# Six-sublayer transformer: softmax attention, linear attention, four mixture-of-experts feed-forward sublayers

A Trainium2 kernel in raw Bass, and a series of changes to it. Each change is traced through the code, then its result is given.

The kernel runs the six entries of SUBLAYERS over 4096 tokens kept in X, with one program per engine and semaphores written out by hand. Each expert sublayer scatters token rows to BUF, streams 39 tiles of 256 rows or 16 tiles of 640 rows through a ring of RING slots, scatters the results to YK and combines them into X. Softmax attention projects and rotates queries and keys, splits each into three BF16 parts, stores them in QKD and reloads them stacked into QS and KS, so that one matmul sums all nine part products and the negated row maximum. Expert buffers and attention buffers are carved over the same arena, so sublayers reuse bytes. Within a sublayer, counts such as s_h, s_y, s_yc, s_yo, s_qd and s_comb order every reuse of a slot.

## The inputs

The reference program's inputs, by name, type and shape:

~~~text
L0_attn_x: float32 [8, 512, 128]
L0_attn_Wq: float32 [128, 128]
L0_attn_bq: float32 [128]
L0_attn_Wk: float32 [128, 128]
L0_attn_bk: float32 [128]
L0_attn_Wv: float32 [128, 128]
L0_attn_bv: float32 [128]
L0_attn_Wo: float32 [128, 128]
L0_attn_bo: float32 [128]
L0_ffn_W1: float32 [8, 128, 512]
L0_ffn_b1: float32 [8, 512]
L0_ffn_W2: float32 [8, 512, 128]
L0_ffn_b2: float32 [8, 128]
L0_ffn_Wr: float32 [128, 8]
L0_ffn_br: float32 [8]
L1_attn_Wq: float32 [128, 128]
L1_attn_Wk: float32 [128, 128]
L1_attn_Wv: float32 [128, 128]
L1_attn_Wo: float32 [128, 128]
L1_ffn_router_w: float32 [16, 128]
L1_ffn_router_b: float32 [16]
L1_ffn_w1: float32 [16, 128, 512]
L1_ffn_b1: float32 [16, 512]
L1_ffn_w2: float32 [16, 512, 128]
L1_ffn_b2: float32 [16, 128]
~~~

## The kernel

This version passes the check below. Parts that the changes do not touch are left out, as marked.

~~~python
from contextlib import ExitStack
import concourse.bass as bass
import numpy as np
from concourse import mybir
ALU = mybir.AluOpType
ACT = mybir.ActivationFunctionType
F32 = mybir.dt.float32
BF16 = mybir.dt.bfloat16
I32 = mybir.dt.int32
U32 = mybir.dt.uint32
AX_X = mybir.AxisListType.X
P = 128
D = 128
BATCHES, SEQ = 8, 512
TOKENS = BATCHES * SEQ
NT = TOKENS // P
GT = SEQ // P
NG = NT // GT
HEADS = 16
HD = D // HEADS
DFF = 512
FC = DFF // P
LN_EPS = 1e-5
CAPACITY = -(-5 * TOKENS * 2 // (4 * 16))
E0, S0 = 8, 2
E1, S1 = 16, CAPACITY // P
MOE = [dict(E=E0, S=S0, tiles=TOKENS * 2 // (S0 * P) + E0 - 1), dict(E=E1, S=S1, tiles=E1)]
assert CAPACITY == S1 * P
SLOTS = max(m["tiles"] * m["S"] * P for m in MOE)
PAIRS = 2 * TOKENS
ROW = D + 1
TAG = 65536.0
NEG = -3.0e38
WROW = FC * P + FC * D + FC + D
FFN0, ATTN, FFN1, LINATTN = range(4)
SUBLAYERS = [FFN0, ATTN, FFN0, FFN1, LINATTN, FFN1]
PARTS = 3
QK_ROWS = PARTS * PARTS * HD
STACK = 96
M_ROW = QK_ROWS
RING = 3
def constant_layout():
    at, out = 0, {}
    for name, n in [("ident", P), ("before", P), ("ones", P), ("tokid", NT), ("eoff", NT * E1),
                    ("keep", E1 * NT), ("jtab", E0 * 16), ("tiletab", MOE[0]["tiles"] * E0),
                    ("trash", SLOTS // P), ("blockmask", D), ("headmask", HEADS),
                    ("rope_c", SEQ), ("rope_s", SEQ)]:
        out[name] = (at, n)
        at += n
    return out, at
def constants():
    lay, n = constant_layout()
    c = np.zeros((P, n), np.float32)
    def put(name, v):
        a, w = lay[name]
        c[:, a:a + w] = np.broadcast_to(v, (P, w))
    p = np.arange(P)
    put("ident", np.eye(P))
    put("before", p[:, None] < p[None, :])
    put("ones", 1.0)
    put("tokid", np.arange(NT)[None, :] * P + p[:, None])
    put("eoff", np.tile(np.arange(E1) - 64.0, NT)[None, :])
    put("keep", np.tile(np.arange(NT) != 0, E1)[None, :])
    put("jtab", np.tile(np.arange(16) * S0 * P, E0)[None, :])
    put("tiletab", np.repeat(np.arange(MOE[0]["tiles"]), E0)[None, :])
    put("trash", PAIRS + np.arange(SLOTS // P)[None, :] * P + p[:, None])
    put("blockmask", (p[:, None] // HD) == (p[None, :] // HD))
    put("headmask", (p[:, None] // HD) == np.arange(HEADS)[None, :])
    inv = (1.0 / 10000.0 ** (np.arange(0, HD, 2) / HD)).astype(np.float32)
    ang = (np.arange(SEQ, dtype=np.float32)[:, None] * inv[None, :]).astype(np.float32).astype(np.float64)
    dim = p % HD
    ang = ang[:, dim % (HD // 2)].T
    put("rope_c", np.cos(ang))
    put("rope_s", np.sin(ang) * np.where(dim < HD // 2, -1.0, 1.0)[:, None])
    return c
WEIGHTS = [("wq", D), ("wqr", D), ("wk", D), ("wkr", D), ("wv", D), ("wo", D),
           ("lq", D), ("lkv", 2 * D), ("lo", D), ("r0", E0), ("r1", E1),
           ("bq", 1), ("bqr", 1), ("bk", 1), ("bkr", 1), ("bv", D), ("bo", D),
           ("rb0", GT * E0), ("rb1", GT * E1)]
def weight_layout():
    at, out = 0, {}
    for name, n in WEIGHTS:
        out[name] = (at, n)
        at += n
    return out, at
def build(nc, x_in, cst_in, w_in, ex0_in, ex1_in, out):
    CL, CN = constant_layout()
    WL, WN = weight_layout()
    ex_in = [ex0_in, ex1_in]
    ctx = ExitStack()
    with ctx:
        def sb(name, shape, dt=F32):
            return ctx.enter_context(nc.sbuf_tensor(name, shape, dt))
        def sem(name):
            return ctx.enter_context(nc.semaphore(name))
        X = sb("X", [P, NT, D])
        CST = sb("CST", [P, CN])
        WT = sb("WT", [P, WN])
        BST = sb("BST", [P, NT, 6])
        LN = sb("LN", [P, 12, NT])
        MEAN, RSTD = LN[:, 0, :], LN[:, 1, :]
        XS = sb("XS", [P, 2, GT, D])
        XT = sb("XT", [P, 2, SEQ])
        PS = ctx.enter_context(nc.psum_tensor("PS", [P, 8 * 512], F32))
        def bank(n, a=0, b=512):
            return PS[:, 512 * n + a:512 * n + b]
        def cst(name):
            a, n = CL[name]
            return CST[:, a:a + n]
        def wt(name):
            a, n = WL[name]
            return WT[:, a:a + n]
        ident = cst("ident")
        ARENA = 162 * 256
        arena = sb("arena", [P, ARENA])
        class Carver:
            def __init__(self):
                self.at = 0
# ... lines 119 to 133 left out
        XR = cv([2, NT, ROW])
        LG = cv([NT, E1])
        RT = [cv([NT, E1]) for _ in range(6)]
        MB = cv([NT, E1], BF16)
        R1 = cv([20, NT])
        SLOT = cv([2, NT], U32)
        GATE = cv([2, NT])
        RE = cv([8, E0])
        ETF = cv([MOE[0]["tiles"]])
        ET = cv([MOE[0]["tiles"]], I32)
        TT = cv([MOE[0]["tiles"], E0])
        JT = cv([E0, 16])
        WE = cv([RING, WROW])
        XP = cv([RING, S1, ROW])
        XPT = cv([RING, S1 * P])
        HT = cv([RING, FC, S1 * P])
        YS = cv([RING, S1, D])
        IDF = cv([RING, 3, S1])
        ID = cv([RING, S1], U32)
        YC = cv([2, 2, GT, D])
        cv = Carver()
        QS = cv([2, HEADS, SEQ], BF16)
        KS = cv([2, HEADS, SEQ], BF16)
        PT = cv([2, 4, GT, SEQ])
        at_main = cv.at
        VA = cv([NT, HEADS, HD + 1])
        VB = cv([2, GT, HEADS, HD + 1])
        MX = cv([2, HEADS, GT])
        NMB = cv([4 * GT], BF16)
        NMF = cv([2, 4 * GT])
        NMT = cv([P], BF16)
        OT = cv([SEQ])
        RD = cv([GT, 4])
        AO = cv([GT, D])
        AT = cv([SEQ])
        cv.at = 0
        QF = cv([2, 2, SEQ])
        QT = cv([2, SEQ])
        QR = cv([2, 2, SEQ])
        QP = cv([2, PARTS, 2, SEQ], BF16)
        assert cv.at <= at_main
        cv = Carver()
        LQM = cv([2, SEQ])
        LQE = cv([2, SEQ])
        LQF = cv([2, SEQ])
        LKM = cv([2, GT, D])
        LKE = cv([2, GT, D])
        LKF = cv([2, GT, D])
        LV = cv([2, GT, D + 1])
        BD = cv([2, D + HEADS])
        LRD = cv([2, GT, HEADS])
        LDN = cv([2, GT, HEADS])
        LAO = cv([2, GT, D])
        LAT = cv([2, SEQ])
        cv = Carver()
        ZERO = cv([4 * ROW * 10])
        ones_bf = sb("ones_bf", [P, P], BF16)
        before_bf = sb("before_bf", [P, P], BF16)
        BUF = nc.dram_tensor("dispatched", (SLOTS + PAIRS, ROW), F32).ap()
        YK = nc.dram_tensor("expert_out", (PAIRS + SLOTS, D), F32).ap()
        QKD = nc.dram_tensor("qk_parts", (BATCHES, 2, PARTS, P, SEQ), BF16).ap()
        ZD = nc.dram_tensor("zero_rows", (2, 4 * SEQ), BF16).ap()
        s_x, s_cst, s_wt = sem("x_loaded"), sem("cst_loaded"), sem("weights_loaded")
        s_zero, s_cleared = sem("zeros_made"), sem("scratch_cleared")
        s_dve, s_pool_chain = sem("dve_step"), sem("pool_step")
        s_var, s_sd = sem("variance_ready"), sem("deviation_ready")
        s_xs, s_tr, s_xt = sem("xs_ready"), sem("xs_transposed"), sem("xt_ready")
# ... lines 201 to 206 left out
        s_we = [sem(f"expert_in{r}") for r in range(RING)]
        s_xpt, s_xpc = sem("tile_transposed"), sem("tile_copied")
        s_h, s_g = sem("hidden_done"), sem("gelu_done")
        s_y, s_yc = sem("y_done"), sem("y_copied")
        s_yo = [sem(f"y_scattered{r}") for r in range(RING)]
        s_yin = [sem(f"y_gathered{u}") for u in range(2)]
        s_comb = sem("group_combined")
        s_final, s_out = sem("x_final"), sem("out_stored")
        s_proj, s_rope, s_rot = sem("projected"), sem("rope_read"), sem("qk_roped")
        s_hi, s_r1, s_mid, s_lo = sem("hi_part"), sem("rest1"), sem("mid_part"), sem("lo_part")
        s_qd = [sem(f"qk_parts_stored{u}") for u in range(2)]
        s_va, s_fill = sem("v_copied"), sem("stack_filled")
# ... lines 219 to 232 left out
        block = ctx.enter_context(nc.Block())
        def ffn_of(L):
            return sum(k in (FFN0, FFN1) for k in SUBLAYERS[:L])
        FFNS = [k for k in SUBLAYERS if k in (FFN0, FFN1)]
        def moe_of(f):
            return MOE[0 if FFNS[f] == FFN0 else 1]
        TILES0 = [sum(moe_of(j)["tiles"] for j in range(f)) for f in range(len(FFNS) + 1)]
        def rounds(f, r):
            return len(range(r, moe_of(f)["tiles"], RING))
        def rounds0(f, r):
            return sum(rounds(j, r) for j in range(f))
        def scattered0(f, r):
            return sum(rounds(j, r) * moe_of(j)["S"] * 16 for j in range(f))
        class Chain:
            def __init__(self, eng, s):
                self.eng, self.s, self.n, self.base = eng, s, 0, 0
            def __call__(self, ins):
                ins.then_inc(self.s, 1)
                self.n += 1
                self.eng.wait_ge(self.s, self.base + self.n)
            def loop(self, i, k, first=0):
                self.start, self.k = self.n, k
                self.base, self.n = i * k + (self.start - first * k), 0
            def ended(self, count):
                assert self.n == self.k, (self.n, self.k)
                self.base, self.n = 0, self.start + count * self.k
        @block.sync
        def _(sp):
# ... lines 261 to 277 left out
            def moe(L):
# ... lines 279 to 284 left out
                def load(i, c):
                    tau, r = i * RING + c, c % RING
                    if not (isinstance(i, int) and i == 0 and c < RING):
                        sp.wait_ge(s_yc, T0 + tau - (RING - 1))
                    sp.dma_start(XP[:, r, 0:S, :], BUF[bass.ds(tau * (S * P), S * P), :]
                                 .rearrange("(j p) c -> p j c", p=P)).then_inc(s_xp[r], 16)
                    if S == S0:
                        e = sp.value_load(ET[0:1, bass.ds(tau, 1)], min_val=0, max_val=E0 - 1)
                    else:
                        e = tau
                    sp.dma_start(WE[:, r, :], ex[bass.ds(e, 1)].rearrange("o p n -> p (o n)"))\
                      .then_inc(s_we[r], 16)
                for c in range(RING):
                    load(0, c)
                whole = tiles // RING - 1
                with sp.Fori(0, whole) as i:
                    for c in range(RING):
                        load(i, RING + c)
                for c in range(RING * (whole + 1), tiles):
                    load(0, c)
                for r in range(RING):
                    sp.wait_ge(s_yo[r], scattered0(f + 1, r))
                src = YK[0:PAIRS, :].rearrange("(k t p) c -> p k t c", k=2, p=P)
                def fetch(i, u):
                    if not (isinstance(i, int) and i == 0):
                        sp.wait_ge(s_comb, i * 2 + (f * NG + u - 1))
                    for k in range(2):
                        sp.dma_start(YC[:, u, k], src[:, k, bass.ds(i * (2 * GT) + u * GT, GT), :])\
                          .then_inc(s_yin[u], 16)
                fetch(0, 0)
                fetch(0, 1)
                with sp.Fori(1, NG // 2) as i:
                    fetch(i, 0)
                    fetch(i, 1)
            def attention(L):
                with sp.Fori(0, NG // 2) as i:
                    for u in range(2):
                        sp.wait_ge(s_lo, i * 2 + u + 1)
                        for w in range(2):
                            sp.dma_start(QKD[bass.ds(i * 2 + u, 1), w].rearrange("o a r t -> r (o a) t"),
                                         QP[:, u, :, w, :]).then_inc(s_qd[u], 16)
                sp.wait_ge(s_qd[0], 32 * NG // 2)
                sp.wait_ge(s_qd[1], 32 * NG // 2)
                def load(b, par, g):
                    hs = slice(4 * g, 4 * g + 4)
                    for a in range(PARTS):
                        src = QKD[bass.ds(b, 1)].rearrange("o w a (h d) t -> (o w) a d h t", d=HD)
                        for c in range(PARTS):
                            r = 24 * a + 8 * c
                            sp.dma_start(QS[r:r + 8, par, hs, :], src[0, a, :, hs, :])\
                              .then_inc(s_st[par][g], 16)
                            sp.dma_start(KS[r:r + 8, par, hs, :], src[1, c, :, hs, :])\
                              .then_inc(s_st[par][g], 16)
                    sp.dma_start(QS[M_ROW:M_ROW + 2, par, hs, :],
                                 ZD.rearrange("a (h t) -> a h t", h=4)).then_inc(s_st[par][g], 16)
                sp.wait_ge(s_fill, 2)
                for b in range(2):
                    for g in range(4):
                        load(b, b, g)
                def iteration(i, par, lo, hi):
                    for g in range(4):
                        gg = g - 1 if g else 3
                        has = (i >= 0 if g == 0 else i + 1 < NG) if lo else True
                        if has and not (lo and g == 0 and i >= NG):
                            bb = i if g == 0 else i + 1
                            pp = par if g == 0 else 1 - par
                            sp.wait_ge(s_nmt, bb * 4 + gg + 1)
                            for k in range(2):
                                sp.dma_start(
                                    QS[M_ROW + k:M_ROW + k + 1, pp, 4 * gg:4 * gg + 4, :]
                                    .rearrange("o h (a t) -> o (h a) t", t=P),
                                    NMT[16 * k:16 * k + 16, :]).then_inc(s_nmi[gg], 16)
                        if (not lo) or (0 <= i and i + 2 < NG):
                            sp.wait_ge(s_e, i * 32 + 8 * g + 8)
                            load(i + 2, par, g)
                iteration(-1, 1, True, True)
                iteration(0, 0, True, True)
                with sp.Fori(0, (LOOP_HI - 3) // 2) as i:
                    iteration(i * 2 + 1, 1, False, False)
                    iteration(i * 2 + 2, 0, False, False)
                for i in range(LOOP_HI - 2, NG + 1):
                    iteration(i, i % 2, True, True)
# ... lines 367 to 375 left out
        def _(pool):
            nc.gpsimd.memset(ZERO[:, :], 0.0).then_inc(s_zero, 1)
            def moe(L):
# ... lines 379 to 381 left out
                if f == 0:
                    pool.wait_ge(s_cleared, CLEARED)
                with pool.Fori(0, NG // 2) as i:
                    for u in range(2):
                        pool.wait_ge(s_xs, i * 2 + (NG * L + u + 1))
                        pool.tensor_copy(XR[:, 1, bass.ds(i * 2 * GT + u * GT, GT), 0:D], XS[:, u])\
                            .then_inc(s_row1, 1)
                pool.wait_ge(s_row0, NG * (f + 1))
                pool.wait_ge(s_row1, NG * (f + 1))
                pool.wait_ge(s_slot, 2 * f + 2)
                for t in range(NT):
                    for k in range(2):
                        pool.indirect_dma_start(BUF, bass.IndirectOffsetOnAxis(ap=SLOT[:, k, t:t + 1], axis=0),
                                                XR[:, k, t, :], None).then_inc(s_disp, 16)
                def scatter(i, c):
                    tau, r = i * RING + c, c % RING
                    pool.wait_ge(s_yc, T0 + tau + 1)
                    pool.nop(nofuse=True)
                    for s in range(S):
                        pool.indirect_dma_start(YK, bass.IndirectOffsetOnAxis(ap=ID[:, r, s:s + 1], axis=0),
                                                YS[:, r, s, :], None).then_inc(s_yo[r], 16)
                whole = tiles // RING
                with pool.Fori(0, whole) as i:
                    for c in range(RING):
                        scatter(i, c)
                for c in range(RING * whole, tiles):
                    scatter(0, c)
            def attention(L):
                with pool.Fori(0, NG // 2) as i:
                    for u in range(2):
                        pool.wait_ge(s_hi, i * 2 + u + 1)
                        pool.tensor_tensor(QR[:, u], QF[:, u], QP[:, u, 0], ALU.subtract).then_inc(s_r1, 1)
                        pool.wait_ge(s_mid, i * 2 + u + 1)
                        pool.tensor_tensor(QP[:, u, 2], QR[:, u], QP[:, u, 1], ALU.subtract).then_inc(s_lo, 1)
                pool.wait_ge(s_qd[0], 32 * NG // 2)
                pool.wait_ge(s_qd[1], 32 * NG // 2)
                pool.memset(QS[64:STACK], 0.0).then_inc(s_fill, 1)
                pool.memset(KS[64:STACK], 1.0).then_inc(s_fill, 1)
                pool.wait_ge(s_fill, 2)
                def values(i, par, wait):
                    if wait:
                        pool.wait_ge(s_av, i * 4)
                    pool.tensor_copy(VB[:, 1 - par], VA[:, bass.ds(i * GT + GT, GT)]).then_inc(s_vb, 1)
                pool.wait_ge(s_va, NG)
                values(-1, 1, False)
                values(0, 0, False)
                with pool.Fori(0, (LOOP_HI - 1) // 2) as i:
                    values(i * 2 + 1, 1, True)
                    values(i * 2 + 2, 0, True)
            for L, kind in enumerate(SUBLAYERS):
                if kind in (FFN0, FFN1):
# ... lines 433 to 436 left out
        def _(act):
            def deviation(L):
                act.wait_ge(s_var, L + 1)
                act.activation(LN[:, 7, :], LN[:, 6, :], ACT.Sqrt).then_inc(s_sd, 1)
            def transposed_group(L, i, u):
                act.wait_ge(s_tr, i * 2 + (NG * L + u + 1))
                act.activation(XT[:, u, :], bank(u), ACT.Copy).then_inc(s_xt, 1)
            def moe(L):
                f = ffn_of(L)
                m, T0 = moe_of(f), TILES0[ffn_of(L)]
                S, tiles = m["S"], m["tiles"]
                func = ACT.Gelu_apprx_tanh if SUBLAYERS[L] == FFN0 else ACT.Gelu
                deviation(L)
                with act.Fori(0, NG // 2) as i:
                    for u in range(2):
                        transposed_group(L, i, u)
                        act.activation(XR[:, 0, bass.ds(i * 2 * GT + u * GT, GT), 0:D], XS[:, u], ACT.Copy)\
                           .then_inc(s_row0, 1)
                act.wait_ge(s_gap, f + 1)
                act.activation(R1[:, 5, :], R1[:, 4, :], ACT.Exp).then_inc(s_ex, 1)
                def gelus(i, c):
                    tau, r = i * RING + c, c % RING
                    for q in range(FC):
                        act.wait_ge(s_h, tau * FC + (T0 * FC + q + 1))
                        if q == 0 and not (isinstance(i, int) and i == 0 and c < RING):
                            act.wait_ge(s_y, T0 + tau - (RING - 1))
                        act.activation(HT[:, r, q, 0:S * P], PS[:, 1024 * (q % 2):1024 * (q % 2) + S * P],
                                       func, bias=WE[:, r, 2 * DFF + q:2 * DFF + q + 1]).then_inc(s_g, 1)
                for c in range(RING):
                    gelus(0, c)
                whole = tiles // RING - 1
                with act.Fori(0, whole) as i:
                    for c in range(RING):
                        gelus(i, RING + c)
                for c in range(RING * (whole + 1), tiles):
                    gelus(0, c)
            def attention(L):
                deviation(L)
                def split(i, u):
                    transposed_group(L, i, u)
                    act.wait_ge(s_rot, i * 2 + (u + 1))
                    if not (isinstance(i, int) and i == 0):
                        act.wait_ge(s_qd[u], i * 32)
                    act.activation(QP[:, u, 0], QF[:, u], ACT.Copy).then_inc(s_hi, 1)
                    act.wait_ge(s_r1, i * 2 + (u + 1))
                    act.activation(QP[:, u, 1], QR[:, u], ACT.Copy).then_inc(s_mid, 1)
                split(0, 0)
                split(0, 1)
                with act.Fori(1, NG // 2) as i:
                    split(i, 0)
                    split(i, 1)
                def iteration(i, par, peeled):
                    has_m = not peeled or i + 1 < NG
                    has_e = not peeled or 0 <= i < NG
                    for s in range(HEADS):
                        g, j = s // 4, s % 4
                        if has_e:
                            exp(i, par, s, 0)
                        if j == 0 and (not peeled or 0 <= 4 * i + g - 2 < 4 * NG):
                            G = i * 4 + (g - 2)
                            act.wait_ge(s_av, G + 1)
                            if not (peeled and 4 * i + g - 2 == 0):
                                act.wait_ge(s_tp, G)
                            act.activation(OT[:, :], bank(6), ACT.Copy).then_inc(s_ot, 1)
                        if j == 3:
                            b, gg = (i, 3) if g == 0 else (i + 1, g - 1)
                            if not peeled or (0 <= b < NG):
                                act.wait_ge(s_nmp, b * 4 + gg + 1)
                                if not (peeled and b == 0 and gg == 0):
                                    bb, g2 = (b, gg - 1) if gg else (b - 1, 3)
                                    act.wait_ge(s_nmi[g2], bb * 32 + 32)
                                act.activation(NMT[0:32, :], bank(7, 0, P)[0:32, :], ACT.Copy).then_inc(s_nmt, 1)
                        if s == 8 and (not peeled or 0 <= i - 1 < NG):
                            act.wait_ge(s_ap, i)
                            act.activation(AT[:, :], bank(7), ACT.Copy).then_inc(s_at, 1)
                        if has_e:
                            exp(i, par, s, 1)
                def exp(i, par, s, w):
                    g, j = s // 4, s % 4
                    act.wait_ge(s_e, i * 32 + (2 * s + w + 1))
                    if w == 0 and j == 0 and not (isinstance(i, int) and 4 * i + g < 2):
                        act.wait_ge(s_av, i * 4 + g - 1)
                    act.activation(PT[:, g % 2, j, 2 * w:2 * w + 2, :],
                                   PS[:, 1024 * w:1024 * w + 1024].rearrange("p (a b) -> p a b", a=2),
                                   ACT.Exp, scale=float(1.0 / np.sqrt(HD))).then_inc(s_exp, 1)
                iteration(-1, 1, True)
                iteration(0, 0, True)
                with act.Fori(0, (LOOP_HI - 1) // 2) as i:
                    iteration(i * 2 + 1, 1, False)
                    iteration(i * 2 + 2, 0, False)
                for i in range(LOOP_HI, NG + 1):
                    iteration(i, i % 2, True)
# ... lines 529 to 543 left out
                def back(i, u):
                    n = i * 2 + (u + 1)
                    act.wait_ge(s_la, n)
                    act.activation(LAT[:, u], bank(7), ACT.Copy).then_inc(s_lat, 1)
# ... lines 548 to 564 left out
        def _(pe):
# ... lines 566 to 572 left out
            def moe(L):
# ... lines 574 to 577 left out
                N = S * P
# ... lines 579 to 599 left out
                Mv = MB.rearrange("p a b -> p (a b)")[:, 0:NT * E]
                pe.matmul(bank(4, 0, NT * E), before_bf[:, :], Mv, start=True, stop=True)
                pe.matmul(bank(5, 0, NT * E), ones_bf[:, :], Mv, start=True, stop=True).then_inc(s_rank, 1)
                pe.wait_ge(s_slot, 2 * f + 2)
                def turn(i, c):
                    tau, r = i * RING + c, c % RING
                    pe.wait_ge(s_xp[r], i * 16 + 16 * (rounds0(f, r) + c // RING + 1))
                    if not (isinstance(i, int) and i == 0 and c == 0):
                        pe.wait_ge(s_xpc, T0 + tau)
                    for s in range(S):
                        mm = pe.transpose(bank(4, P * s, P * s + P), XP[:, r, s, 0:D], ident)
                    mm.then_inc(s_xpt, 1)
                def hidden(i, c):
                    tau, r = i * RING + c, c % RING
                    pe.wait_ge(s_we[r], i * 16 + 16 * (rounds0(f, r) + c // RING + 1))
                    pe.wait_ge(s_xpc, T0 + tau + 1)
                    for q in range(FC):
                        if not (isinstance(i, int) and i == 0 and c == 0 and q < 2):
                            pe.wait_ge(s_g, tau * FC + (T0 * FC + q - 1))
                        for a in range(0, N, 512):
                            b = min(N, a + 512)
                            mm = pe.matmul(PS[:, 1024 * (q % 2) + a:1024 * (q % 2) + b],
                                           WE[:, r, q * P:q * P + P], XPT[:, r, a:b], start=True, stop=True)
                        mm.then_inc(s_h, 1)
                def outputs(i, c):
                    tau, r = i * RING + c, c % RING
                    pe.wait_ge(s_g, tau * FC + (T0 * FC + FC))
                    if not (isinstance(i, int) and i == 0 and c == 0):
                        pe.wait_ge(s_yc, T0 + tau)
                    for s in range(S):
                        for q in range(FC):
                            mm = pe.matmul(PS[:, 3072 + P * s:3072 + P * s + P], HT[:, r, q, P * s:P * s + P],
                                           WE[:, r, DFF + q * D:DFF + q * D + D], start=(q == 0), stop=(q == FC - 1))
                    mm.then_inc(s_y, 1)
                turn(0, 0)
                turn(0, 1)
                hidden(0, 0)
                whole = (tiles - 2) // RING
                def steps(i):
                    for c in range(1, RING + 1):
                        turn(i, c + 1)
                        hidden(i, c)
                        outputs(i, c - 1)
                steps(0)
                with pe.Fori(1, whole) as i:
                    steps(i)
                for c in range(RING * whole + 1, tiles + 1):
                    if c + 1 < tiles:
                        turn(0, c + 1)
                    if c < tiles:
                        hidden(0, c)
                    outputs(0, c - 1)
            def attention(L):
                def front(i, u):
                    pe.wait_ge(s_xt, i * 2 + (NG * L + u + 1))
                    first = isinstance(i, int) and i == 0 and u == 0
                    for n, w in enumerate(("wq", "wqr", "wk", "wkr")):
                        if not first:
                            pe.wait_ge(s_rope, i * 8 + (4 * u + n - 3))
                        pe.matmul(bank(2 + n), wt(w), XT[:, u, :], start=True, stop=True).then_inc(s_proj, 1)
                    if not first:
                        pe.wait_ge(s_va, i * 2 + u)
# ... lines 662 to 675 left out
                def iteration(i, par, peeled):
                    has_m = not peeled or i + 1 < NG
                    has_e = not peeled or 0 <= i < NG
                    for s in range(HEADS):
                        g, j = s // 4, s % 4
                        if has_e and j == 0:
                            pe.wait_ge(s_nmi[g], i * 32 + 32)
                        if has_e:
                            scores(i, par, s, 0)
                        if has_m:
                            if j == 0:
                                pe.wait_ge(s_st[1 - par][g], half(i, 1, par) * LOADS)
                            maxima(i, par, s, 0)
                            maxima(i, par, s, 1)
                        if has_e:
                            scores(i, par, s, 1)
                        if has_m:
                            maxima(i, par, s, 2)
                            maxima(i, par, s, 3)
                        if not peeled or 0 <= 4 * i + g - 1 < 4 * NG:
                            weigh(i, par, g, j, peeled)
                        misc(i, par, s, peeled)
                def half(i, ahead, par):
                    if isinstance(i, int):
                        return (i + ahead) // 2 + 1
                    return HALF[0] + (1 if (par == 1 and ahead == 1) else 0)
# ... lines 702 to 708 left out
                def maxima(i, par, s, a):
                    if not (isinstance(i, int) and i == -1 and s == 0 and a < 2):
                        pe.wait_ge(s_mr, i * 64 + (64 + 4 * s + a - 1))
                    pe.matmul(bank(4 + a % 2), QS[0:STACK, 1 - par, s, P * a:P * a + P], KS[0:STACK, 1 - par, s, :],
                              start=True, stop=True).then_inc(s_m, 1)
                def weigh(i, par, g, k, peeled):
                    gg = (g - 1) % 4
# ... lines 716 to 728 left out
                def misc(i, par, s, peeled):
                    g, j = s // 4, s % 4
                    def earlier(what, n):
                        n_int = n if isinstance(n, int) else None
                        if n_int is None or n_int > 0:
                            pe.wait_ge(what, n)
                    def clamp(n, top):
                        return max(0, min(n, top)) if isinstance(n, int) else n
                    if j == 1:
                        if peeled and not 0 <= 4 * i + g - 2 < 4 * NG:
                            return
                        G = i * 4 + (g - 2)
# ... lines 741 to 772 left out
                HALF = [0]
# ... lines 774 to 782 left out
            def linear(L):
                KVb = PS[:, 1024:2048].rearrange("p (a b) -> p a b", a=GT)
                def f1(i, u):
                    transpose_group(L, i, u)
                def f2(i, u):
                    n = i * 2 + (u + 1)
                    pe.wait_ge(s_xt, n + NG * L)
                    pe.matmul(bank(4), wt("lq"), XT[:, u, :], start=True, stop=True).then_inc(s_lq, 1)
                def f3(i, u):
                    n = i * 2 + (u + 1)
# ... lines 793 to 859 left out
        def _(dve):
# ... lines 861 to 895 left out
            def moe(L):
# ... lines 897 to 926 left out
                def bc(v):
                    return v.unsqueeze(2).to_broadcast((P, NT, E))
# ... lines 929 to 1000 left out
                    chain(dve.reciprocal(r[15], r[14]))
                    for k in range(2):
                        chain(dve.scalar_tensor_tensor(out=GATE[:, k, :], in0=r[17 + k], scalar=0.5, in1=r[15],
                                                       op0=ALU.mult, op1=ALU.mult))
                dve.tensor_copy(RE[:, 7, 0:1], GATE[:, 0, 0:1]).then_inc(s_slot, 1)
                def tile_in(i, c):
                    tau, r_ = i * RING + c, c % RING
                    dve.wait_ge(s_xpt, T0 + tau + 1)
                    if not (isinstance(i, int) and i == 0 and c < RING):
                        dve.wait_ge(s_h, (tau - (RING - 1)) * FC + T0 * FC)
                    dve.tensor_copy(XPT[:, r_, 0:S * P], PS[:, 2048:2048 + S * P]).then_inc(s_xpc, 1)
                def tile_out(i, c, steps):
                    tau, r_ = i * RING + c, c % RING
                    if not (isinstance(i, int) and i == 0 and c < RING):
                        dve.wait_ge(s_yo[r_], i * (16 * S) + 16 * S * (c // RING) + scattered0(f, r_))
                    idf = XP[:, r_, 0:S, D]
                    trash = cst("trash")[:, bass.ds(tau * S, S)]
                    a = [IDF[:, r_, k, 0:S] for k in range(3)]
                    dve.tensor_scalar(a[0], idf, tag, None, ALU.is_ge).then_inc(s_dve, 1)
                    steps.n += 1
                    steps(dve.scalar_tensor_tensor(out=a[1], in0=idf, scalar=tag, in1=trash,
                                                   op0=ALU.subtract, op1=ALU.subtract))
                    steps(dve.tensor_tensor(a[2], a[0], a[1], ALU.mult))
                    steps(dve.tensor_tensor(ID[:, r_, 0:S], a[2], trash, ALU.add))
                    dve.wait_ge(s_y, T0 + tau + 1)
                    dve.tensor_tensor(YS[:, r_, 0:S, :], PS[:, 3072:3072 + S * P].rearrange("p (a b) -> p a b", a=S),
                                      WE[:, r_, WROW - D:WROW].unsqueeze(1).to_broadcast((P, S, D)), ALU.add)\
                       .then_inc(s_yc, 1)
                tile_in(0, 0)
# ... lines 1030 to 1045 left out
                with dve.Fori(0, NG // 2) as i:
                    chain.loop(i, 2 if last else 4)
                    for u in range(2):
                        dve.wait_ge(s_yin[u], i * 32 + 32 * (NG // 2 * f + 1))
                        t0 = i * (2 * GT) + GT * u
                        for k in range(2):
# ... lines 1052 to 1056 left out
                            if last and k == 1:
                                ins.then_inc(s_comb, 1)
                            else:
                                chain(ins)
                        if not last:
                            group_stats(t0).then_inc(s_comb, 1)
                    chain.ended(NG // 2)
                dve.wait_ge(s_comb, NG * (f + 1))
            def stats_loop():
                with dve.Fori(0, NG) as i:
                    chain.loop(i, 1)
                    chain(group_stats(i * GT))
                    chain.ended(NG)
            def attention(L):
                dve.memset(VA[:, :, :, HD:HD + 1], 1.0).then_inc(s_dve, 1)
                chain.n += 1
                rc, rs = cst("rope_c"), cst("rope_s")
# ... lines 1074 to 1078 left out
                def rope(i, u):
                    n = i * 10 + 5 * u
                    if not (isinstance(i, int) and i == 0):
                        dve.wait_ge(s_lo, i * 2 + (u - 1))
                    for k, (b0, b1) in enumerate((("bq", "bqr"), ("bk", "bkr"))):
                        dve.wait_ge(s_proj, n + (2 * k + 1))
# ... lines 1085 to 1092 left out
                    dve.tensor_tensor(VA[:, bass.ds(i * (2 * GT) + GT * u, GT), :, 0:HD],
                                      bank(6).rearrange("p (t h d) -> p t h d", t=GT, h=HEADS),
                                      wt("bv").rearrange("p (h d) -> p h d", h=HEADS).unsqueeze(1)
                                      .to_broadcast((P, GT, HEADS, HD)), ALU.add).then_inc(s_va, 1)
                norm(0, 0)
                norm(0, 1)
# ... lines 1099 to 1110 left out
                def iteration(i, par, peeled, steps):
                    has_m = not peeled or i + 1 < NG
                    for s in range(HEADS):
                        g, j = s // 4, s % 4
                        if j == 2 and (not peeled or 0 <= 4 * i + g - 2 < 4 * NG):
                            G = i * 4 + (g - 2)
                            gg = (g - 2) % 4
                            sums = bank(7).rearrange("p (a h r) -> p a h r", a=GT, h=4)
                            dve.wait_ge(s_tp, G + 1)
                            steps(dve.reciprocal(RD[:, :, :], sums[:, :, :, HD]))
                            if gg == 0 and not (peeled and 4 * i + g - 2 < 4):
                                dve.wait_ge(s_ap, i)
                            dve.tensor_tensor(AO.rearrange("p a (h d) -> p a h d", h=HEADS)[:, :, 4 * gg:4 * gg + 4, :],
                                              sums[:, :, :, 0:HD],
                                              RD.unsqueeze(3).to_broadcast((P, GT, 4, HD)), ALU.mult)\
                               .then_inc(s_td, 1)
                        if s == 12 and (not peeled or 0 <= i - 1 < NG):
                            dve.wait_ge(s_op, i)
                            xb = X[:, bass.ds(i * GT - GT, GT), :]
                            steps(dve.tensor_tensor(xb, bank(7).rearrange("p (a b) -> p a b", a=GT), xb, ALU.add))
                            dve.tensor_tensor(xb, xb, wt("bo").unsqueeze(1).to_broadcast((P, GT, D)), ALU.add)\
                               .then_inc(s_od, 1)
                        if has_m:
                            for a in range(GT):
                                dve.wait_ge(s_m, i * 64 + (64 + 4 * s + a + 1))
                                dve.tensor_reduce(MX[:, 0, s, a:a + 1], bank(4 + a % 2), AX_X, ALU.max)\
                                   .then_inc(s_mr, 1)
                            if j == 3:
                                mx = MX[:, 0, 4 * g:4 * g + 4, :].rearrange("p a b -> p (a b)")
                                dve.wait_ge(s_mr, i * 64 + (64 + 4 * s + 4))
                                if not (peeled and i == -1 and g == 0):
                                    dve.wait_ge(s_nmp, i * 4 + 4 + g)
                                steps(dve.tensor_scalar(NMB[:, :], mx, -1.0, None, ALU.mult))
                                steps(dve.tensor_copy(NMF[:, 0, :], NMB[:, :]))
                                dve.scalar_tensor_tensor(out=NMF[:, 1, :], in0=mx, scalar=-1.0, in1=NMB[:, :],
                                                         op0=ALU.mult, op1=ALU.subtract).then_inc(s_nmf, 1)
# ... lines 1147 to 1240 left out
                    stats_loop()
                else:
                    linear(L)
            dve.tensor_copy(RE[:, 7, 0:1], cst("ones")[:, 0:1]).then_inc(s_final, NG)
CLEARED = 16 * (SLOTS // (P * 40) + PAIRS // (P * 32) + 1)
LOOP_HI = NG - 1
LOADS = 16 * (2 * PARTS * PARTS + 1)
def kernel(**inputs):
    import concourse.bacc as _bacc
    from concourse import mybir as _mybir
    from concourse.bass_utils import run_bass_kernel_spmd as _run
    a = {k: np.asarray(v) for k, v in inputs.items()}
    turned = (np.arange(D) // HD) * HD + (np.arange(D) + HD // 2) % HD
    def column(v):
        return v.reshape(P, 1)
    def every(v, n=1):
        return np.broadcast_to(np.tile(v.reshape(1, -1), (1, n)), (P, v.size * n))
    parts = {
        "wq": a["L0_attn_Wq"].T, "wqr": a["L0_attn_Wq"][turned].T,
        "wk": a["L0_attn_Wk"].T, "wkr": a["L0_attn_Wk"][turned].T,
        "wv": a["L0_attn_Wv"].T, "wo": a["L0_attn_Wo"].T,
        "lq": a["L1_attn_Wq"].T, "lkv": np.concatenate([a["L1_attn_Wk"].T, a["L1_attn_Wv"].T], 1),
        "lo": a["L1_attn_Wo"].T, "r0": a["L0_ffn_Wr"], "r1": a["L1_ffn_router_w"].T,
        "bq": column(a["L0_attn_bq"]), "bqr": column(a["L0_attn_bq"][turned]),
        "bk": column(a["L0_attn_bk"]), "bkr": column(a["L0_attn_bk"][turned]),
        "bv": every(a["L0_attn_bv"]), "bo": every(a["L0_attn_bo"]),
        "rb0": every(a["L0_ffn_br"], GT), "rb1": every(a["L1_ffn_router_b"], GT),
    }
    weights = np.ascontiguousarray(np.concatenate([parts[n] for n, _ in WEIGHTS], 1))
    def experts(w1, b1, w2, b2):
        e = w1.shape[0]
        return np.ascontiguousarray(np.concatenate([
            w1,
            w2.reshape(e, FC, P, D).transpose(0, 2, 1, 3).reshape(e, P, FC * D),
            b1.reshape(e, FC, P).transpose(0, 2, 1),
            np.broadcast_to(b2[:, None, :], (e, P, D))], 2))
    arrays = {
        "x": np.ascontiguousarray(a["L0_attn_x"].reshape(TOKENS, D)),
        "constants": constants(),
        "weights": weights,
        "experts0": experts(a["L0_ffn_W1"], a["L0_ffn_b1"], a["L0_ffn_W2"], a["L0_ffn_b2"]),
        "experts1": experts(a["L1_ffn_w1"], a["L1_ffn_b1"], a["L1_ffn_w2"], a["L1_ffn_b2"]),
    }
    nc = _bacc.Bacc("TRN2", target_bir_lowering=False, num_devices=1)
    args = [nc.dram_tensor(n, v.shape, _mybir.dt.from_np(v.dtype), kind="ExternalInput").ap()
            for n, v in arrays.items()]
    out = nc.dram_tensor("out", (TOKENS, D), F32, kind="ExternalOutput").ap()
    build(nc, *args, out)
    r = _run(nc, [arrays], core_ids=[0])
    return r.results[0]["out"].reshape(BATCHES, SEQ, D)
~~~

## The check

Each version is built for the chip and then run in the instruction-level simulator with its race detector on. The run must end, and the outputs must be finite and agree with the reference within bounds. A version can fail by a data race (a PSUM bank conflict among them), a semaphore race, a deadlock, NaN or inf, wrong values, a read of memory that it has not written, or a refusal by the build. The simulator fills memory that was never written with NaN and refuses most reads of bytes that still belong to an earlier tile.

## Change 1, to the kernel above

~~~diff
--- before.py
+++ after.py
@@ -38,7 +38,8 @@
 QK_ROWS = PARTS * PARTS * HD
 STACK = 96
 M_ROW = QK_ROWS
-RING = 3
+RING = 4
+PAIR = 2
 def constant_layout():
     at, out = 0, {}
     for name, n in [("ident", P), ("before", P), ("ones", P), ("tokid", NT), ("eoff", NT * E1),
@@ -145,8 +146,8 @@
         JT = cv([E0, 16])
         WE = cv([RING, WROW])
         XP = cv([RING, S1, ROW])
-        XPT = cv([RING, S1 * P])
-        HT = cv([RING, FC, S1 * P])
+        XPT = cv([PAIR, S1 * P])
+        HT = cv([PAIR, FC, S1 * P])
         YS = cv([RING, S1, D])
         IDF = cv([RING, 3, S1])
         ID = cv([RING, S1], U32)
@@ -458,9 +459,9 @@
                     tau, r = i * RING + c, c % RING
                     for q in range(FC):
                         act.wait_ge(s_h, tau * FC + (T0 * FC + q + 1))
-                        if q == 0 and not (isinstance(i, int) and i == 0 and c < RING):
-                            act.wait_ge(s_y, T0 + tau - (RING - 1))
-                        act.activation(HT[:, r, q, 0:S * P], PS[:, 1024 * (q % 2):1024 * (q % 2) + S * P],
+                        if q == 0 and not (isinstance(i, int) and i == 0 and c < PAIR):
+                            act.wait_ge(s_y, T0 + tau - (PAIR - 1))
+                        act.activation(HT[:, c % PAIR, q, 0:S * P], PS[:, 1024 * (q % 2):1024 * (q % 2) + S * P],
                                        func, bias=WE[:, r, 2 * DFF + q:2 * DFF + q + 1]).then_inc(s_g, 1)
                 for c in range(RING):
                     gelus(0, c)
@@ -619,7 +620,7 @@
                         for a in range(0, N, 512):
                             b = min(N, a + 512)
                             mm = pe.matmul(PS[:, 1024 * (q % 2) + a:1024 * (q % 2) + b],
-                                           WE[:, r, q * P:q * P + P], XPT[:, r, a:b], start=True, stop=True)
+                                           WE[:, r, q * P:q * P + P], XPT[:, c % PAIR, a:b], start=True, stop=True)
                         mm.then_inc(s_h, 1)
                 def outputs(i, c):
                     tau, r = i * RING + c, c % RING
@@ -628,7 +629,7 @@
                         pe.wait_ge(s_yc, T0 + tau)
                     for s in range(S):
                         for q in range(FC):
-                            mm = pe.matmul(PS[:, 3072 + P * s:3072 + P * s + P], HT[:, r, q, P * s:P * s + P],
+                            mm = pe.matmul(PS[:, 3072 + P * s:3072 + P * s + P], HT[:, c % PAIR, q, P * s:P * s + P],
                                            WE[:, r, DFF + q * D:DFF + q * D + D], start=(q == 0), stop=(q == FC - 1))
                     mm.then_inc(s_y, 1)
                 turn(0, 0)
@@ -1004,11 +1005,11 @@
                                                        op0=ALU.mult, op1=ALU.mult))
                 dve.tensor_copy(RE[:, 7, 0:1], GATE[:, 0, 0:1]).then_inc(s_slot, 1)
                 def tile_in(i, c):
-                    tau, r_ = i * RING + c, c % RING
+                    tau = i * RING + c
                     dve.wait_ge(s_xpt, T0 + tau + 1)
-                    if not (isinstance(i, int) and i == 0 and c < RING):
-                        dve.wait_ge(s_h, (tau - (RING - 1)) * FC + T0 * FC)
-                    dve.tensor_copy(XPT[:, r_, 0:S * P], PS[:, 2048:2048 + S * P]).then_inc(s_xpc, 1)
+                    if not (isinstance(i, int) and i == 0 and c < PAIR):
+                        dve.wait_ge(s_h, (tau - (PAIR - 1)) * FC + T0 * FC)
+                    dve.tensor_copy(XPT[:, c % PAIR, 0:S * P], PS[:, 2048:2048 + S * P]).then_inc(s_xpc, 1)
                 def tile_out(i, c, steps):
                     tau, r_ = i * RING + c, c % RING
                     if not (isinstance(i, int) and i == 0 and c < RING):
~~~

The change deepens the expert ring from three slots to four and gives XPT and HT two slots each, indexed by `c % PAIR`, with the reuse waits counted in PAIR. Two things are to be checked: whether the s_h and s_y thresholds in tile_in and gelus cover the last reads of the slot being overwritten, and whether `c % PAIR` names the same slot for a tile in every peeled and looped call.

`hidden` increments s_h once per q, on the last matmul of that q, so tile tau has read XPT when s_h is T0*FC + 4*(tau + 1). Tile tau overwrites the slot of tile tau - 2, whose count is T0*FC + 4*(tau - 1); `tile_in` waits for exactly that with `(tau - (PAIR - 1)) * FC + T0 * FC`. `outputs` increments s_y on its last matmul, and `gelus` waits for T0 + tau - 1, the end of tile tau - 2. One increment covers the earlier matmuls, because the Trainium skill's page "TensorE: Matmul & The Clock Gate" states that they complete in program order. PE issues hidden(c - 2) before turn(c) and outputs(c - 2) before hidden(c), so neither tighter wait closes a circle.

Here tau = 4*i + c, and 4 is even, so c % PAIR equals tau % 2. That covers `gelus(i, RING + c)` with c from 4 to 7, PE's `steps` with c from 1 to 4, and tails at i = 0 up to c = 38. Writer and reader therefore name one slot for each tile.

Verdict: it passes the check.

Result: the version passed the check.

## Change 2, on top of change 1

~~~diff
--- before.py
+++ after.py
@@ -146,8 +146,8 @@
         JT = cv([E0, 16])
         WE = cv([RING, WROW])
         XP = cv([RING, S1, ROW])
-        XPT = cv([PAIR, S1 * P])
-        HT = cv([PAIR, FC, S1 * P])
+        XPT = cv([RING, S1 * P])
+        HT = cv([RING, FC, S1 * P])
         YS = cv([RING, S1, D])
         IDF = cv([RING, 3, S1])
         ID = cv([RING, S1], U32)
~~~

The change carves XPT and HT with RING slots instead of PAIR, leaving every index and wait as it was. Two things are to be checked: whether the buffers carved after HT, up to YC, stay within the arena and are finished with before attention writes VA over any shared bytes, and whether hidden, gelus, outputs and tile_in agree on the slot each tile uses.

XPT now takes 4 * 640 = 2,560 words and HT 10,240, and the printed carves from XR through YC add up to 38,138 of ARENA's 41,472 words. VA starts at word 32,768, so late expert buffers can share its bytes. SP fetches YC only after `sp.wait_ge(s_yo[r], scattered0(f + 1, r))` for all four slots: 320, 320, 320 and 288 before attention. These are full totals, which the Trainium skill's page "DMA: Bandwidth & Descriptors" takes as all data landed, so YS and ID have been read. Each scatter waited for s_yc, which follows s_y, so HT has been read too. DVE combines behind s_yin and ends `moe` with s_comb at 8; its memset of VA comes after that wait.

`tile_in` and `hidden` both index XPT with `c % PAIR`, and `gelus` and `outputs` do the same for HT. With RING = 4 this is tau % 2 in every call. The waits still name tile tau - 2, the slot's previous user, and slots 2 and 3 are neither written nor read.

Verdict: it passes the check.

Result: the version passed the check.

## Change 3, to the kernel above

~~~diff
--- before.py
+++ after.py
@@ -1255,14 +1255,16 @@
         return v.reshape(P, 1)
     def every(v, n=1):
         return np.broadcast_to(np.tile(v.reshape(1, -1), (1, n)), (P, v.size * n))
+    by_dim = np.arange(D).reshape(HEADS, HD).T.reshape(-1)
+    rotated = turned[by_dim]
     parts = {
-        "wq": a["L0_attn_Wq"].T, "wqr": a["L0_attn_Wq"][turned].T,
-        "wk": a["L0_attn_Wk"].T, "wkr": a["L0_attn_Wk"][turned].T,
+        "wq": a["L0_attn_Wq"][by_dim].T, "wqr": a["L0_attn_Wq"][rotated].T,
+        "wk": a["L0_attn_Wk"][by_dim].T, "wkr": a["L0_attn_Wk"][rotated].T,
         "wv": a["L0_attn_Wv"].T, "wo": a["L0_attn_Wo"].T,
         "lq": a["L1_attn_Wq"].T, "lkv": np.concatenate([a["L1_attn_Wk"].T, a["L1_attn_Wv"].T], 1),
         "lo": a["L1_attn_Wo"].T, "r0": a["L0_ffn_Wr"], "r1": a["L1_ffn_router_w"].T,
-        "bq": column(a["L0_attn_bq"]), "bqr": column(a["L0_attn_bq"][turned]),
-        "bk": column(a["L0_attn_bk"]), "bkr": column(a["L0_attn_bk"][turned]),
+        "bq": column(a["L0_attn_bq"][by_dim]), "bqr": column(a["L0_attn_bq"][rotated]),
+        "bk": column(a["L0_attn_bk"][by_dim]), "bkr": column(a["L0_attn_bk"][rotated]),
         "bv": every(a["L0_attn_bv"]), "bo": every(a["L0_attn_bo"]),
         "rb0": every(a["L0_ffn_br"], GT), "rb1": every(a["L1_ffn_router_b"], GT),
     }
~~~

The change reorders the output rows of the query and key projections, rotated copies and biases included, from head-major to dimension-major through by_dim. Two things are to be checked: whether each row of QF meets the rope_c and rope_s angle and sign of its own dimension, and whether the QKD rearrange in load picks the eight dimensions of one head for each head of QS and KS.

`by_dim` sends position 16*d + h to row 8*h + d, so QF row p now holds dimension p // 16 of head p % 16. `constants` still sets `dim = p % HD`, which gives rope_c and rope_s row p the angle and sign of dimension p % 8. The two agree only where p // 16 == p % 8: two rows in each block of sixteen, 16 of 128. Row 64 is dimension 4 of head 0, whose angle equals dimension 0's, yet it gets dimension 0's sign of -1 in place of 1. Most rows are thus rotated wrongly; this fault acts first, before anything is stored.

`load` views QKD as `"o w a (h d) t -> (o w) a d h t"` with d=HD, so head 0 of QS and KS takes rows 0 to 7. In the new order those are dimension 0 of heads 0 to 7. Head 1 takes rows 8 to 15, dimension 0 of heads 8 to 15. This second fault alone makes each score a sum over eight different heads.

wv stays head-major, so correct values are weighted by wrong probabilities and added to X.

Verdict: it gives wrong values.

Result: the version gave wrong values.

~~~text
output 0 (8, 512, 128): relative error 3.076e-01 (under 2e-2 is asked for); farthest at (2, 476, 107): -2.9787724018096924 for -1.1638342142105103
~~~

## Change 4, on top of change 1

~~~diff
--- before.py
+++ after.py
@@ -69,7 +69,7 @@
     put("headmask", (p[:, None] // HD) == np.arange(HEADS)[None, :])
     inv = (1.0 / 10000.0 ** (np.arange(0, HD, 2) / HD)).astype(np.float32)
     ang = (np.arange(SEQ, dtype=np.float32)[:, None] * inv[None, :]).astype(np.float32).astype(np.float64)
-    dim = p % HD
+    dim = p // HEADS
     ang = ang[:, dim % (HD // 2)].T
     put("rope_c", np.cos(ang))
     put("rope_s", np.sin(ang) * np.where(dim < HD // 2, -1.0, 1.0)[:, None])
@@ -155,6 +155,7 @@
         cv = Carver()
         QS = cv([2, HEADS, SEQ], BF16)
         KS = cv([2, HEADS, SEQ], BF16)
+        at_weights = cv.at
         PT = cv([2, 4, GT, SEQ])
         at_main = cv.at
         VA = cv([NT, HEADS, HD + 1])
@@ -167,7 +168,7 @@
         RD = cv([GT, 4])
         AO = cv([GT, D])
         AT = cv([SEQ])
-        cv.at = 0
+        cv.at = at_weights
         QF = cv([2, 2, SEQ])
         QT = cv([2, SEQ])
         QR = cv([2, 2, SEQ])
@@ -192,7 +193,7 @@
         before_bf = sb("before_bf", [P, P], BF16)
         BUF = nc.dram_tensor("dispatched", (SLOTS + PAIRS, ROW), F32).ap()
         YK = nc.dram_tensor("expert_out", (PAIRS + SLOTS, D), F32).ap()
-        QKD = nc.dram_tensor("qk_parts", (BATCHES, 2, PARTS, P, SEQ), BF16).ap()
+        QKD = nc.dram_tensor("qk_parts", (BATCHES, 2, 2 * PARTS - 1, P, SEQ), BF16).ap()
         ZD = nc.dram_tensor("zero_rows", (2, 4 * SEQ), BF16).ap()
         s_x, s_cst, s_wt = sem("x_loaded"), sem("cst_loaded"), sem("weights_loaded")
         s_zero, s_cleared = sem("zeros_made"), sem("scratch_cleared")
@@ -318,30 +319,36 @@
                     fetch(i, 0)
                     fetch(i, 1)
             def attention(L):
-                with sp.Fori(0, NG // 2) as i:
-                    for u in range(2):
-                        sp.wait_ge(s_lo, i * 2 + u + 1)
-                        for w in range(2):
-                            sp.dma_start(QKD[bass.ds(i * 2 + u, 1), w].rearrange("o a r t -> r (o a) t"),
-                                         QP[:, u, :, w, :]).then_inc(s_qd[u], 16)
-                sp.wait_ge(s_qd[0], 32 * NG // 2)
-                sp.wait_ge(s_qd[1], 32 * NG // 2)
+                def store(b, u):
+                    sp.wait_ge(s_lo, b + 1)
+                    for w, a, n in ((0, 0, PARTS), (1, 0, PARTS), (1, PARTS, PARTS - 1)):
+                        sp.dma_start(QKD[bass.ds(b, 1), w, a:a + n].rearrange("o a r t -> r (o a) t"),
+                                     QP[:, u, 0:n, w, :]).then_inc(s_qd[u], 16)
                 def load(b, par, g):
                     hs = slice(4 * g, 4 * g + 4)
-                    for a in range(PARTS):
-                        src = QKD[bass.ds(b, 1)].rearrange("o w a (h d) t -> (o w) a d h t", d=HD)
-                        for c in range(PARTS):
-                            r = 24 * a + 8 * c
-                            sp.dma_start(QS[r:r + 8, par, hs, :], src[0, a, :, hs, :])\
-                              .then_inc(s_st[par][g], 16)
-                            sp.dma_start(KS[r:r + 8, par, hs, :], src[1, c, :, hs, :])\
-                              .then_inc(s_st[par][g], 16)
+                    n = PARTS * HD
+                    q, k = [QKD[bass.ds(b, 1), w].rearrange("o a (d h) t -> (o a d) (h t)", h=HEADS)
+                            [:, 4 * g * SEQ:4 * (g + 1) * SEQ] for w in range(2)]
+                    for turn in range(PARTS):
+                        sp.dma_start(QS[turn * n:turn * n + n, par, hs, :].rearrange("r h t -> r (h t)"),
+                                     q[0:n]).then_inc(s_st[par][g], 16)
+                        sp.dma_start(KS[turn * n:turn * n + n, par, hs, :].rearrange("r h t -> r (h t)"),
+                                     k[turn * HD:turn * HD + n]).then_inc(s_st[par][g], 16)
                     sp.dma_start(QS[M_ROW:M_ROW + 2, par, hs, :],
                                  ZD.rearrange("a (h t) -> a h t", h=4)).then_inc(s_st[par][g], 16)
+                store(0, 0)
+                store(1, 1)
                 sp.wait_ge(s_fill, 2)
                 for b in range(2):
+                    sp.wait_ge(s_qd[b], STORES)
                     for g in range(4):
                         load(b, b, g)
+                    store(2 + b, b)
+                with sp.Fori(2, NG // 2) as i:
+                    store(i * 2, 0)
+                    store(i * 2 + 1, 1)
+                sp.wait_ge(s_qd[0], STORES * NG // 2)
+                sp.wait_ge(s_qd[1], STORES * NG // 2)
                 def iteration(i, par, lo, hi):
                     for g in range(4):
                         gg = g - 1 if g else 3
@@ -408,17 +415,16 @@
                 for c in range(RING * whole, tiles):
                     scatter(0, c)
             def attention(L):
+                pool.wait_ge(s_comb, NG * ffn_of(L))
+                pool.memset(QS[64:STACK], 0.0).then_inc(s_fill, 1)
+                pool.memset(KS[64:STACK], 1.0).then_inc(s_fill, 1)
+                pool.wait_ge(s_fill, 2)
                 with pool.Fori(0, NG // 2) as i:
                     for u in range(2):
                         pool.wait_ge(s_hi, i * 2 + u + 1)
                         pool.tensor_tensor(QR[:, u], QF[:, u], QP[:, u, 0], ALU.subtract).then_inc(s_r1, 1)
                         pool.wait_ge(s_mid, i * 2 + u + 1)
                         pool.tensor_tensor(QP[:, u, 2], QR[:, u], QP[:, u, 1], ALU.subtract).then_inc(s_lo, 1)
-                pool.wait_ge(s_qd[0], 32 * NG // 2)
-                pool.wait_ge(s_qd[1], 32 * NG // 2)
-                pool.memset(QS[64:STACK], 0.0).then_inc(s_fill, 1)
-                pool.memset(KS[64:STACK], 1.0).then_inc(s_fill, 1)
-                pool.wait_ge(s_fill, 2)
                 def values(i, par, wait):
                     if wait:
                         pool.wait_ge(s_av, i * 4)
@@ -477,7 +483,7 @@
                     transposed_group(L, i, u)
                     act.wait_ge(s_rot, i * 2 + (u + 1))
                     if not (isinstance(i, int) and i == 0):
-                        act.wait_ge(s_qd[u], i * 32)
+                        act.wait_ge(s_qd[u], i * STORES)
                     act.activation(QP[:, u, 0], QF[:, u], ACT.Copy).then_inc(s_hi, 1)
                     act.wait_ge(s_r1, i * 2 + (u + 1))
                     act.activation(QP[:, u, 1], QR[:, u], ACT.Copy).then_inc(s_mid, 1)
@@ -1245,7 +1251,8 @@
             dve.tensor_copy(RE[:, 7, 0:1], cst("ones")[:, 0:1]).then_inc(s_final, NG)
 CLEARED = 16 * (SLOTS // (P * 40) + PAIRS // (P * 32) + 1)
 LOOP_HI = NG - 1
-LOADS = 16 * (2 * PARTS * PARTS + 1)
+STORES = 16 * 3
+LOADS = 16 * (2 * PARTS + 1)
 def kernel(**inputs):
     import concourse.bacc as _bacc
     from concourse import mybir as _mybir
~~~

The change reads QKD and the rope tables dimension-major, merges the QS and KS loads, moves the QF group to at_weights, and starts fills and loads before all stores finish. Two things are to be checked: whether the row order of wq, wk and their biases matches load and rope_c, and whether the early writes to QS and KS touch only bytes and QKD batches whose earlier accesses have completed.

`dim = p // HEADS` gives row p of rope_c and rope_s the angle and sign of dimension p // 16. `parts` still builds "wq" from `a["L0_attn_Wq"].T` and "bq" from `column(a["L0_attn_bq"])`, so QF row p is dimension p % 8 of head p // 8. The two agree in 16 of 128 rows; row 1, dimension 1 of head 0, is turned by dimension 0's angle. That fault acts first. Then `load` splits the rows as `(d h)` with h=HEADS, so head 0 takes rows 0, 16, up to 112. Those are dimension 0 of heads 0, 2, up to 14: a second fault, mixing heads in every score.

The early writes hold. Pool waits for s_comb at 8 before filling QS and KS, and the QF group now starts at word 16,384, where KS ends. Loads of batch b wait for s_fill at 2 and s_qd[b] at 48, the three 16-counts of `store(b, b)`; `store(2 + b, b)` is issued afterwards.

So the data arrives in order but in the wrong rows, and X receives finite, wrong attention.

Verdict: it gives wrong values.

Result: the version gave wrong values.

~~~text
output 0 (8, 512, 128): relative error 3.097e-01 (under 2e-2 is asked for); farthest at (0, 112, 15): 0.6621733903884888 for 2.5252492427825928
~~~

## Change 5, to the kernel above

~~~diff
--- before.py
+++ after.py
@@ -38,7 +38,8 @@
 QK_ROWS = PARTS * PARTS * HD
 STACK = 96
 M_ROW = QK_ROWS
-RING = 3
+RING = 4
+PAIR = 2
 def constant_layout():
     at, out = 0, {}
     for name, n in [("ident", P), ("before", P), ("ones", P), ("tokid", NT), ("eoff", NT * E1),
@@ -154,6 +155,7 @@
         cv = Carver()
         QS = cv([2, HEADS, SEQ], BF16)
         KS = cv([2, HEADS, SEQ], BF16)
+        at_weights = cv.at
         PT = cv([2, 4, GT, SEQ])
         at_main = cv.at
         VA = cv([NT, HEADS, HD + 1])
@@ -166,7 +168,7 @@
         RD = cv([GT, 4])
         AO = cv([GT, D])
         AT = cv([SEQ])
-        cv.at = 0
+        cv.at = at_weights
         QF = cv([2, 2, SEQ])
         QT = cv([2, SEQ])
         QR = cv([2, 2, SEQ])
~~~

The change sets RING to four, defines PAIR without using it, and carves QF, QT, QR and QP from at_weights, over PT instead of QS. Two things are to be checked: whether the four-slot expert buffers fit the arena and are finished with before attention writes VA over any shared bytes, and whether every read of QF, QR and QP completes before exp writes PT.

With four slots everywhere the printed carves from XR through YC total 38,138 words, inside 41,472. VA starts at word 32,768, so bytes can be shared. `scatter` waits for `T0 + tau + 1` on s_yc, and DVE raises s_yc only behind s_y, so each tile's HT has been read. SP waits for every s_yo total before fetching YC, which ends the reads of YS and ID. DVE combines behind s_yin, and `dve.wait_ge(s_comb, NG * (f + 1))`, 8 here, precedes its memset of VA.

QF, QT, QR and QP take 8,192 words from 16,384, the first half of PT. Pool's reads of QF and QR, and ACT's before them through s_hi and s_mid, precede s_lo, which SP waits for before each store. Eight DMAs per u give 128, and SP waits for 128 on both s_qd before issuing the NMT copies that raise s_nmi. In `iteration(-1, 1, True)`, at s = 11, ACT waits for s_nmi[0] at 32. Its first `exp` comes in iteration 0, after that wait.

Verdict: it passes the check.

Result: the version passed the check.

## Change 6, on top of change 5

~~~diff
--- before.py
+++ after.py
@@ -38,8 +38,7 @@
 QK_ROWS = PARTS * PARTS * HD
 STACK = 96
 M_ROW = QK_ROWS
-RING = 4
-PAIR = 2
+RING = 3
 def constant_layout():
     at, out = 0, {}
     for name, n in [("ident", P), ("before", P), ("ones", P), ("tokid", NT), ("eoff", NT * E1),
~~~

The change returns RING to three and removes PAIR, while QF, QT, QR and QP stay carved from at_weights. Two things are to be checked: whether the stores from QP, counted by s_qd, are complete before exp first writes the same bytes of PT, and whether the peeled and looped tile ranges of each engine cover every tile once, with matching semaphore counts, at that depth.

Each u has four batches of two stores, 4 * 2 * 16 = 128, and SP waits for `32 * NG // 2` = 128 on both s_qd. Only then can it issue the two NMT copies that bring s_nmi[0] to 32. ACT waits for that 32 in `iteration(-1, 1, True)` at s = 11, where b is 0 and gg is 1. `has_e` is false there, so the first write of PT by `exp` falls in iteration 0. The stores have read QP by then, and the reads of QF and QR precede s_lo, on which each store waited.

At RING = 3, 39 tiles give SP and ACT 3 peeled, 12 trips of 3 and no tail; 16 tiles give 3, 4 trips and tile 15. PE's `steps` reach c = 36 or 12, and the tails finish hidden and outputs through tile 38 or 15. Pool runs 13 trips, or 5 and tile 15. DVE's tile loops are in lines left out, but the kernel above passed with the same lines at this depth. Slot counts match: tile 38 waits for 16 * (12 + 1) = 208 on s_xp[2], which 13 loads supply. In the third expert sublayer, tile 15 waits for 16 * (26 + 6) = 512, and 32 loads have been counted.

Verdict: it passes the check.

Result: the version passed the check.
